# A change to a kernel

A Trainium2 kernel in Tile for eight cores. Each change is traced through the code before it is run; then its result is given, and at the end why.

## The inputs

From the reference program:

~~~python
kernel_name = 'mk_flamingo_gated_d1_seqx_r2_9602ef'
~~~

The reference program's inputs, by name, type and shape, before any split over the cores:

~~~text
x: bfloat16 [4, 1024, 1024]
ctx_1024: bfloat16 [4, 1024, 512]
g_xattn: bfloat16 [1]
g_ffn: bfloat16 [1]
L0_xattn_Wq: bfloat16 [128, 512]
L0_xattn_bq: bfloat16 [128]
L0_xattn_Wk: bfloat16 [128, 512]
L0_xattn_bk: bfloat16 [128]
L0_ffn_W: bfloat16 [1024, 1024]
L0_ffn_b: bfloat16 [1024]
L0_ffn_lora_A: bfloat16 [8, 16, 1024]
L0_ffn_lora_B: bfloat16 [8, 1024, 16]
L0_ffn_gate_w: bfloat16 [8, 1024]
L0_ffn_gate_b: bfloat16 [8]
~~~

## The kernel

This version passes the check below.

~~~python
import concourse.bass as bass
import concourse.tile as tile
from concourse import mybir
from concourse.libnrt import (
    PhysicalAddress,
    get_dma_mask_from_physical,
    logical_to_physical_core_id,
)
from concourse.masks import make_identity
BF = mybir.dt.bfloat16
F32 = mybir.dt.float32
F32R = mybir.dt.float32r
ALU = mybir.AluOpType
ACTF = mybir.ActivationFunctionType
AX = mybir.AxisListType
POOL = mybir.EngineType.Pool
def input_shard_spec():
    bat = ("core_a", "core_b")
    all8 = ("core_a", "core_b", "hbm")
    return {
        "x": (bat, "hbm", None),
        "ctx_1024": (bat, "hbm", None),
        "L0_ffn_W": (all8, None),
        "L0_ffn_lora_A": (all8, None, None),
        "L0_ffn_lora_B": (None, all8, None),
        "L0_ffn_gate_w": (all8, None),
    }
def _bcast(ap, n):
    return ap.rearrange("(o d) -> o d", o=1).to_broadcast([128, n])
def kernel(tc, ins, outs):
    nc = tc.nc
    out = outs[0]
    x, ctx = ins["x"], ins["ctx_1024"]
    AW = 18
    PB = 8 * AW
    pieces = [(0, 0, 512), (0, 512, 512)]
    pieces += [(lt, 256 * j, 256) for lt in (1, 2, 3) for j in range(4)]
    NP = len(pieces)
    with (
        tc.sbuf_pool(name="const", bufs=1) as cp,
        tc.sbuf_pool(name="work", bufs=2) as wp,
        tc.sbuf_pool(name="small", bufs=4) as sp,
        tc.psum_pool(name="pst", bufs=2) as pst,
    ):
        KT_own = cp.tile([128, 512], F32R, name="KT_own")
        KT_sib = cp.tile([128, 512], F32R, name="KT_sib")
        PT_own = [cp.tile([128, 2, 8, 128], BF, name=f"PT_own{i}") for i in range(2)]
        PT_sib = [cp.tile([128, 2, 8, 128], BF, name=f"PT_sib{i}") for i in range(2)]
        payw = cp.tile([128, 1024], BF, name="payw")
        payb = cp.tile([128, PB + 128], BF, name="payb")
        WT = cp.tile([128, 8, 1024], BF, name="WT")
        LT = cp.tile([128, 8, PB + 128], BF, name="LT")
        ots = [cp.tile([128, pieces[i][2]], BF, name=f"ot{i}") for i in range(NP)]
        recv = [cp.tile([128, 7, pieces[i][2]], BF, name=f"recv{i}") for i in range(NP)]
        nc.scalar.preload_act_table_set("natural_log_exp_and_others")
        ctx_sb = cp.tile([128, 4, 512], BF, name="ctx_sb")
        ctx_v = ctx.rearrange("b (t p) c -> p (b t) c", p=128)
        wqk = cp.tile([128, 2, 512], BF, name="wqk")
        bqk = cp.tile([128, 2], BF, name="bqk")
        gts = cp.tile([128, 2], BF, name="gts")
        x_sb = cp.tile([128, 4, 2, 512], BF, name="x_sb")
        W_sb = cp.tile([128, 1024], BF, name="W_sb")
        ag = cp.tile([17, 1024], BF, name="ag")
        lb = cp.tile([128, 8, 16], BF, name="lb")
        b_sb = cp.tile([128, 1024], BF, name="b_sb")
        gb_sb = cp.tile([128, 8], BF, name="gb_sb")
        ident = cp.tile([128, 128], BF, name="ident")
        warm = cp.tile([128, 512], BF, name="warm")
        one = cp.tile([128, 1], F32, name="one")
        eps = cp.tile([128, 1], F32, name="eps")
        iota8 = cp.tile([128, 8], mybir.dt.uint32, name="iota8")
        bg = cp.tile([128, 1024], F32, name="bg")
        x1 = [cp.tile([128, 1024], F32, name=f"x1_{i}") for i in range(4)]
        wT = cp.tile([128, 2, 4, 128], BF, name="wT")
        cT = cp.tile([128, 2, 4, 256], BF, name="cT")
        QT = cp.tile([128, 512], F32R, name="QT")
        bqf = cp.tile([128, 2], F32, name="bqf")
        th = cp.tile([128, 2], F32, name="th")
        ng1 = cp.tile([128, 1], F32, name="ng1")
        xT = cp.tile([128, 4, 8, 128], BF, name="xT")
        payb_f = payb[:, 0:PB].rearrange("p (q f) -> p q f", q=8)
        nc.scalar.dma_start(wqk[:, 0], ins["L0_xattn_Wk"][:, :])
        for i in range(2):
            nc.sync.dma_start(ctx_sb[:, 2 * i : 2 * i + 2], ctx_v[:, 2 * i : 2 * i + 2])
        with nc.allow_non_contiguous_dma("bias columns"):
            nc.scalar.dma_start(bqk[:, 0:1], ins["L0_xattn_bk"].rearrange("(d o) -> d o", o=1))
        nc.scalar.dma_start(wqk[:, 1], ins["L0_xattn_Wq"][:, :])
        nc.scalar.dma_start(gts[:, 0:1], _bcast(ins["g_xattn"], 1))
        nc.scalar.dma_start(gts[:, 1:2], _bcast(ins["g_ffn"], 1))
        make_identity(nc, ident[:])
        with nc.allow_non_contiguous_dma("bias columns"):
            nc.gpsimd.dma_start(bqk[:, 1:2], ins["L0_xattn_bq"].rearrange("(d o) -> d o", o=1))
        pid_sp = nc.sync.partition_id()
        h_sp = pid_sp % 2
        x_v = x.rearrange("b (t p) c -> p (b t) c", p=128)
        def load_x(eng, h, u):
            for j in range(2):
                off = h * 512 if j == 0 else 512 - h * 512
                eng.dma_start(x_sb[:, 2 * u : 2 * u + 2, j, :], x_v[:, 2 * u : 2 * u + 2, bass.ds(off, 512)])
        load_x(nc.sync, h_sp, 0)
        nc.sync.dma_start(W_sb[:], ins["L0_ffn_W"][:, :])
        nc.sync.dma_start(lb[:], ins["L0_ffn_lora_B"].rearrange("e o r -> o e r"))
        nc.sync.dma_start(ag[0:16], ins["L0_ffn_lora_A"].rearrange("e r d -> (e r) d"))
        nc.sync.dma_start(ag[16:17], ins["L0_ffn_gate_w"][:, :])
        nc.vector.memset(warm[:], 0.0)
        nc.vector.memset(eps[:], 1e-5)
        nc.vector.memset(one[:], 1.0)
        nc.vector.memset(payb_f[:, :, 17:18], 0.0)
        order = {mybir.EngineType.PE, mybir.EngineType.Activation, mybir.EngineType.DVE, POOL, mybir.EngineType.SP}
        with (
            tc.collective(
                replica_groups=[list(range(8))],
                shared_outs=[KT_sib[:], WT[:], LT[:]] + [t[:] for t in PT_sib] + [t[:] for t in recv],
                sems=6 + NP,
            ) as cc,
            tc.manual_schedule(engines=order),
        ):
            s_w, s_k, s_p0, s_p1, s_l, s_b = cc.sems[:6]
            s_out = cc.sems[6:]
            def route(arm, t):
                me = arm.logical % 8
                ph = logical_to_physical_core_id(
                    arm.logical - me + t, arm.node_id_4, trn_type="TRN2"
                )
                pa = PhysicalAddress.from_phys(ph, node_id=arm.node_id_4)
                return pa, get_dma_mask_from_physical(arm.pa.phys, ph)
            def send_sib(dst, src, sem):
                counts = set()
                for arm in tc.SwitchCoreId([POOL]):
                    pa, mask = route(arm, (arm.logical % 8) ^ 1)
                    cc.remote_dma(
                        dst, src, remote_sem=sem, pid=pa.pnc, routing_id=pa.rid, dma_engine_mask=mask
                    )
                    counts.add(mask.bit_count())
                (n,) = counts
                return n
            def send_out(i, src):
                for arm in tc.SwitchCoreId([POOL]):
                    me = arm.logical % 8
                    if me == 0:
                        total = 0
                        for r in range(1, 8):
                            ph = logical_to_physical_core_id(
                                arm.logical + r, arm.node_id_4, trn_type="TRN2"
                            )
                            total += get_dma_mask_from_physical(ph, arm.pa.phys).bit_count()
                        cc.wait_inc(s_out[i], total, acquire=[recv[i][:]])
                    else:
                        pa, mask = route(arm, 0)
                        cc.remote_dma(
                            recv[i][:, me - 1],
                            src,
                            remote_sem=s_out[i],
                            pid=pa.pnc,
                            routing_id=pa.rid,
                            dma_engine_mask=mask,
                            local_sem=s_l,
                        )
                        if i == NP - 1:
                            cc.wait_inc(
                                s_l,
                                NP * mask.bit_count(),
                                acquire_for_writing=[t[:] for t in ots],
                                block_collective=True,
                            )
            h_dve = nc.vector.partition_id() % 2
            h_pool = nc.gpsimd.partition_id() % 2
            def w_t(j, eng):
                pw = pst.tile([128, 4, 128], BF, name="tp")
                for c in range(4):
                    nc.tensor.transpose(pw[:, c], wqk[:, j, c * 128 : (c + 1) * 128], ident[:])
                if eng == 0:
                    nc.vector.tensor_copy(wT[:, j], pw[:])
                else:
                    nc.scalar.copy(wT[:, j], pw[:])
            def c_t(g):
                for h in range(2):
                    pc = pss.tile([128, 2, 2, 128], BF, name="ct")
                    for t in range(2):
                        for c in range(2):
                            cc_ = (2 * h + c) * 128
                            nc.tensor.transpose(pc[:, c, t], ctx_sb[:, 2 * g + t, cc_ : cc_ + 128], ident[:])
                    nc.vector.tensor_copy(cT[:, g, 2 * h : 2 * h + 2], pc[:].rearrange("p c t n -> p c (t n)"))
            def proj(pk, j, src, dst, g, eng):
                for c in range(4):
                    nc.tensor.matmul(pk[:], wT[:, j, c], src(c), start=(c == 0), stop=(c == 3))
                d = dst[:, g * 256 : (g + 1) * 256]
                if eng == 0:
                    nc.vector.tensor_scalar(
                        out=d, in0=pk[:], scalar1=bqf[:, j : j + 1], scalar2=None, op0=ALU.add
                    )
                else:
                    nc.scalar.activation(d, pk[:], ACTF.Identity, bias=bqf[:, j : j + 1], scale=1.0)
            def proj_k(g):
                pk = psm.tile([128, 256], F32, name="mm")
                proj(pk, 0, lambda c: cT[:, g, c], KT_own, g, 0)
            def proj_q(g):
                pk = pss.tile([128, 256], F32, name="ct")
                proj(pk, 1, lambda c: cT[:, g, c], QT, g, g)
            def pay_w():
                pwt = pst.tile([128, 8, 128], BF, name="tp")
                for q in range(8):
                    nc.tensor.transpose(pwt[:, q], W_sb[:, q * 128 : (q + 1) * 128], ident[:])
                return pwt
            def pay_t():
                pt = pst.tile([128, 272], BF, name="tp")
                pag = pt[:, 0:144].rearrange("p (q f) -> p q f", q=8)
                for q in range(8):
                    nc.tensor.transpose(pag[:, q, 0:17], ag[:, q * 128 : (q + 1) * 128], ident[0:17, 0:17])
                nc.tensor.transpose(pt[:, 144:272], lb[:].rearrange("p e r -> p (e r)"), ident[:])
                return pag, pt[:, 144:272]
            def x_t(j, u):
                pt = pst.tile([128, 2, 4, 128], BF, name="tp")
                for t in range(2):
                    for k in range(4):
                        nc.tensor.transpose(
                            pt[:, t, k], x_sb[:, 2 * u + t, j, k * 128 : (k + 1) * 128], ident[:]
                        )
                return pt
            def x_e(j, u, pt, eng):
                dst = xT[:, 2 * u : 2 * u + 2, 4 * j : 4 * j + 4]
                if eng == 0:
                    nc.vector.tensor_copy(dst, pt)
                else:
                    nc.scalar.copy(dst, pt)
            with (
                tc.psum_pool(name="pss", bufs=4, reuse_waits="tile") as pss,
                tc.psum_pool(name="psk", bufs=2, reuse_waits="tile") as psm,
            ):
                wps = psm.tile([128, 512], F32, name="mm")
                for i in range(5):
                    nc.tensor.matmul(wps[:], warm[:, 0:128], warm[:], start=True, stop=True)
                c_t(0)
                w_t(0, 1)
                nc.vector.tensor_copy(bqf[:, 0:1], bqk[:, 0:1])
                c_t(1)
                proj_k(0)
                w_t(1, 1)
                proj_k(1)
                n_p = send_sib(KT_sib[:], KT_own[:], s_k)
                nc.scalar.activation(th[:], gts[:], ACTF.Exp, scale=2.0)
                nc.vector.tensor_copy(bqf[:, 1:2], bqk[:, 1:2])
                nc.vector.tensor_scalar_add(th[:], th[:], 1.0)
                nc.vector.reciprocal(th[:], th[:])
                x00 = x_t(0, 0)
                x_e(0, 0, x00[:], 1)
                proj_q(0)
                nc.vector.tensor_scalar(out=th[:], in0=th[:], scalar1=-2.0, scalar2=1.0, op0=ALU.mult, op1=ALU.add)
                proj_q(1)
                x10 = x_t(1, 0)
                load_x(nc.gpsimd, h_pool, 1)
                cc.wait_inc(s_k, n_p, acquire=[KT_sib[:]])
            def pay_evac_w(pwt):
                nc.scalar.activation(payw[:].rearrange("p (q f) -> p q f", q=8), pwt[:], ACTF.Copy, scale=th[:, 1:2])
            def pay_evac_t(pag, plb):
                nc.scalar.copy(payb_f[:, :, 0:17], pag[:, :, 0:17])
                nc.scalar.activation(payb[:, PB : PB + 128], plb, ACTF.Copy, scale=th[:, 1:2])
            def pay_send(dst, src, sem):
                return cc.remote_dma_broadcast_einops(
                    dst[:], src[:], remote_sem=sem, repeat="R p f -> S p R f"
                )
            def xm_mm(lt, j, pm, gs=(0, 1), ks=range(8)):
                PT = (PT_own, PT_sib)[j]
                for g in gs:
                    for k in ks:
                        nc.tensor.matmul(
                            pm[:, g * 256 : (g + 1) * 256].rearrange("p (a b) -> p a b", a=2),
                            xT[:, lt, k],
                            PT[g][:, :, (k + 4 * j) % 8],
                            start=(k == 0),
                            stop=(k == 7),
                        )
            xmv, xrs = {}, {}
            def x_mean_act(lt):
                mv = sp.tile([128, 2], F32, name="mva")
                scr = wp.tile([128, 1024], BF, name="x1n")
                nc.scalar.activation(
                    scr[:], x_sb[:, lt].rearrange("p a b -> p (a b)"), ACTF.Copy, scale=-1.0 / 1024,
                    accum_out=mv[:, 1:2],
                )
                xmv[lt] = mv
            def x_var_act(lt):
                mv = xmv[lt]
                ss = sp.tile([128, 1], F32, name="ss")
                scr = wp.tile([128, 1024], BF, name="x1n")
                nc.scalar.activation(
                    scr[:], x_sb[:, lt].rearrange("p a b -> p (a b)"), ACTF.Square, bias=mv[:, 1:2],
                    scale=1.0, accum_out=ss[:],
                )
                rs = sp.tile([128, 1], F32, name="rsa")
                nc.scalar.activation(rs[:], ss[:], ACTF.Ln, bias=eps[:], scale=1.0 / 1024)
                nc.scalar.activation(rs[:], rs[:], ACTF.Exp, scale=-0.5)
                nc.scalar.activation(mv[:, 0:1], mv[:, 1:2], ACTF.Copy, scale=-1.0)
                xrs[lt] = rs
            def stats(src, tag):
                st = sp.tile([128, 2, 6], F32, name="st" + tag)
                for j in range(2):
                    nc.vector.bn_stats(st[:, j], src[:, 512 * j : 512 * j + 512])
                mv = sp.tile([128, 2], F32, name="mv" + tag)
                nc.vector.bn_aggr(mv[:], st[:].rearrange("p a b -> p (a b)"))
                rs = sp.tile([128, 1], F32, name="rs" + tag)
                nc.scalar.activation(rs[:], mv[:, 1:2], ACTF.Ln, bias=eps[:], scale=1.0)
                nc.scalar.activation(rs[:], rs[:], ACTF.Exp, scale=-0.5)
                return mv, rs
            xnb, st1, x1bs, X1Ts, xgTs, xst, lns = {}, {}, {}, {}, {}, {}, {}
            def x_stats(lt):
                xmv[lt], xrs[lt] = stats(x_sb[:, lt].rearrange("p a b -> p (a b)"), "x")
            def x_bn(lt, j):
                if j == 0:
                    xst[lt] = sp.tile([128, 2, 6], F32, name="stx")
                nc.vector.bn_stats(xst[lt][:, j], x_sb[:, lt, j])
            def x_bn_end(lt):
                mv = sp.tile([128, 2], F32, name="mvx")
                nc.vector.bn_aggr(mv[:], xst[lt][:].rearrange("p a b -> p (a b)"))
                rs = sp.tile([128, 1], F32, name="rsx")
                nc.scalar.activation(rs[:], mv[:, 1:2], ACTF.Ln, bias=eps[:], scale=1.0)
                nc.scalar.activation(rs[:], rs[:], ACTF.Exp, scale=-0.5)
                xmv[lt], xrs[lt] = mv, rs
            def xm_ev_half(lt, j, g, pm, mid=None):
                c0 = h_dve * 512 if j == 0 else 512 - h_dve * 512
                cols = bass.ds(c0 + 256 * g, 256)
                sl = slice(256 * g, 256 * g + 256)
                nc.vector.scalar_tensor_tensor(
                    out=x1[lt][:, cols], in0=pm[:, sl], scalar=xrs[lt][:], in1=x_sb[:, lt, j, sl],
                    op0=ALU.mult, op1=ALU.add,
                )
                if mid:
                    mid()
                nc.vector.bn_stats(st1[lt][:, j + g], x1[lt][:, cols])
            def xm_ev(lt, j, pm):
                cols = bass.ds(h_dve * 512 if j == 0 else 512 - h_dve * 512, 512)
                nc.vector.scalar_tensor_tensor(
                    out=x1[lt][:, cols], in0=pm, scalar=xrs[lt][:], in1=x_sb[:, lt, j], op0=ALU.mult, op1=ALU.add
                )
                if j == 0:
                    st1[lt] = sp.tile([128, 3 if lt == 3 else 2, 6], F32, name=f"st1_{lt}", bufs=1)
                nc.vector.bn_stats(st1[lt][:, j], x1[lt][:, cols])
            with tc.psum_pool(name="psb", bufs=3, reuse_waits="tile") as psb:
                pes, nms, Ps, sms, pts = {}, {}, {}, {}, {}
                def e_own(qt):
                    pes[qt] = psb.tile([128, 2, 512], F32, name="big")
                    q0 = QT[:, qt * 128 : (qt + 1) * 128]
                    nc.tensor.matmul(pes[qt][:, 0], q0, KT_own[:], start=True, stop=True)
                def e_sib(qt):
                    q0 = QT[:, qt * 128 : (qt + 1) * 128]
                    nc.tensor.matmul(pes[qt][:, 1], q0, KT_sib[:], start=True, stop=True)
                def mx_own(qt):
                    nms[qt] = sp.tile([128, 2], F32, name="nm")
                    nc.vector.tensor_reduce(
                        out=nms[qt][:, 0:1], in_=pes[qt][:, 0], axis=AX.X, op=ALU.max, negate=True
                    )
                def mx_sib(qt):
                    nc.vector.tensor_reduce(
                        out=nms[qt][:, 1:2], in_=pes[qt][:, 1], axis=AX.X, op=ALU.max, negate=True
                    )
                def comb(qt):
                    (nc.vector if qt < 2 else nc.gpsimd).tensor_scalar(
                        out=nms[qt][:, 0:1], in0=nms[qt][:, 0:1], scalar1=nms[qt][:, 1:2], scalar2=None, op0=ALU.min
                    )
                def mx_all(qt):
                    nms[qt] = sp.tile([128, 2], F32, name="nm")
                    nc.vector.tensor_reduce(
                        out=nms[qt][:, 0:1], in_=pes[qt][:], axis=AX.XY, op=ALU.max, negate=True
                    )
                def exp(qt):
                    P = wp.tile([128, 1024], BF, name="P" if qt < 2 else "x1n")
                    sm = sp.tile([128, 1], F32, name="sm")
                    nc.scalar.activation(
                        P[:], pes[qt][:].rearrange("p a b -> p (a b)"), ACTF.Exp, bias=nms[qt][:, 0:1], scale=1.0,
                        accum_out=sm[:],
                    )
                    Ps[qt], sms[qt] = P, sm
                def nrm(qt):
                    nc.vector.tensor_scalar(
                        out=Ps[qt][:], in0=Ps[qt][:], scalar1=sms[qt][:], scalar2=th[:, 0:1],
                        op0=ALU.mult, op1=ALU.mult,
                    )
                def rcp(qt):
                    sc = sp.tile([128, 1], F32, name="sc")
                    nc.vector.reciprocal(sc[:], sms[qt][:])
                    sms[qt] = sc
                def p_t(qt, pt=None):
                    if pt is None:
                        pt = pst.tile([128, 8, 128], BF, name="tp")
                    for k in range(8):
                        nc.tensor.transpose(pt[:, k], Ps[qt][:, k * 128 : (k + 1) * 128], ident[:])
                    pts[qt] = pt[:, 0:8]
                def p_e(qt, eng):
                    dst = PT_own[qt // 2][:, qt % 2]
                    if eng == 0:
                        nc.vector.tensor_copy(dst, pts[qt])
                    else:
                        nc.scalar.copy(dst, pts[qt])
                def diag(qt):
                    dg = sp.tile([128, 128], BF, name="dg")
                    nc.vector.tensor_scalar(
                        out=dg[:], in0=ident[:], scalar1=sms[qt][:], scalar2=th[:, 0:1], op0=ALU.mult, op1=ALU.mult
                    )
                    return dg
                def p_d(qt, dg, dst, k0, n):
                    for k in range(n):
                        nc.tensor.matmul(
                            dst[:, k], Ps[qt][:, (k0 + k) * 128 : (k0 + k + 1) * 128], dg[:], start=True, stop=True
                        )
                e_own(0)
                mx_own(0)
                e_own(1)
                mx_own(1)
                x_e(1, 0, x10[:], 1)
                e_own(2)
                pwt = pay_w()
                pay_evac_w(pwt)
                n_w = pay_send(WT, payw, s_w)
                e_sib(0)
                mx_sib(0)
                comb(0)
                e_sib(1)
                mx_sib(1)
                comb(1)
                e_sib(2)
                mx_all(2)
                wps = pst.tile([128, 512], F32, name="tp")
                for i in range(5):
                    nc.tensor.matmul(wps[:], warm[:, 0:128], warm[:], start=True, stop=True)
                exp(0)
                exp(1)
                e_own(3)
                e_sib(3)
                mx_all(3)
                exp(2)
                rcp(0)
                rcp(1)
                nrm(1)
                xu = psb.tile([128, 2, 2, 4, 128], BF, name="big")
                for j in range(2):
                    for t in range(2):
                        for k in range(4):
                            nc.tensor.transpose(
                                xu[:, j, t, k], x_sb[:, 2 + t, j, k * 128 : (k + 1) * 128], ident[:]
                            )
                p_t(1)
                nrm(0)
                p_t(0)
                rcp(2)
                exp(3)
                p2 = psb.tile([128, 8, 128], F32, name="big")
                p_d(2, diag(2), p2, 0, 8)
                rcp(3)
                dg3 = diag(3)
                p_e(0, 0)
                p_e(1, 1)
                send_sib(PT_sib[0][:], PT_own[0][:], s_p0)
                p3b = pst.tile([128, 4, 128], F32, name="tp")
                p3a = pst.tile([128, 4, 128], F32, name="tp")
                pmb = psb.tile([128, 2, 512], F32, name="big")
                xm_mm(0, 0, pmb[:, 0], (0,), range(0, 4))
                p_d(3, dg3, p3b, 4, 4)
                nc.scalar.copy(PT_own[1][:, 0], p2[:])
                p_d(3, dg3, p3a, 0, 4)
                xm_mm(0, 0, pmb[:, 0], (0,), range(4, 8))
                xm_mm(1, 0, pmb[:, 1], (0,))
                nc.vector.tensor_copy(PT_own[1][:, 1, 4:8], p3b[:])
                nc.scalar.copy(PT_own[1][:, 1, 0:4], p3a[:])
                send_sib(PT_sib[1][:], PT_own[1][:], s_p1)
                nc.vector.tensor_scalar(out=ng1[:], in0=th[:, 0:1], scalar1=-1.0, scalar2=None, op0=ALU.mult)
                x_bn(0, 0)
                x_bn(0, 1)
                x_e(0, 1, xu[:, 0], 1)
                x_e(1, 1, xu[:, 1], 1)
                x_bn_end(0)
                x_bn(1, 0)
                x_bn(1, 1)
                x_bn_end(1)
                xm_mm(0, 0, pmb[:, 0], (1,))
                xm_mm(1, 0, pmb[:, 1], (1,))
                xm_ev(0, 0, pmb[:, 0])
                xm_ev(1, 0, pmb[:, 1])
            cc.wait_inc(s_p0, n_p, acquire=[PT_sib[0][:]])
            cc.wait_inc(s_p1, n_p, acquire=[PT_sib[1][:]])
            cc.wait_inc(s_w, n_w, acquire=[WT[:]])
            def xm(lt, j):
                pm = psm.tile([128, 512], F32, name="mm")
                xm_mm(lt, j, pm)
                xm_ev(lt, j, pm[:])
            def ln_a(lt, engs):
                mv = sp.tile([128, 2], F32, name="mv1")
                nc.vector.bn_aggr(mv[:], st1[lt][:].rearrange("p a b -> p (a b)"))
                rs = sp.tile([128, 1], F32, name="rs1")
                nc.scalar.activation(rs[:], mv[:, 1:2], ACTF.Ln, bias=eps[:], scale=1.0)
                nc.scalar.activation(rs[:], rs[:], ACTF.Exp, scale=-0.5)
                nb = sp.tile([128, 1], F32, name="nb")
                nc.gpsimd.tensor_scalar(
                    out=nb[:], in0=xmv[lt][:, 0:1], scalar1=xrs[lt][:], scalar2=ng1[:], op0=ALU.mult, op1=ALU.mult
                )
                xnb[lt] = nb
                nm = None
                if 1 in engs and lt == 1:
                    nm = sp.tile([128, 1], F32, name="nm1")
                    nc.gpsimd.tensor_scalar(
                        out=nm[:], in0=mv[:, 0:1], scalar1=rs[:], scalar2=-1.0, op0=ALU.mult, op1=ALU.mult
                    )
                lns[lt] = (mv, rs, nm, engs)
            def ln(lt, engs):
                ln_a(lt, engs)
                ln_b(lt)
            def ln_b(lt, mid=None):
                mv, rs, nm, engs = lns[lt]
                if 1 in engs and nm is None:
                    nm = sp.tile([128, 1], F32, name="nm1")
                    nc.vector.tensor_scalar(
                        out=nm[:], in0=mv[:, 0:1], scalar1=rs[:], scalar2=-1.0, op0=ALU.mult, op1=ALU.mult
                    )
                if mid:
                    mid()
                x1n = wp.tile([128, 1024], BF, name="x1n")
                x1b = cp.tile([128, 1024], F32, name=f"x1b{lt}")
                st1[lt] = (x1n,)
                x1bs[lt] = x1b
                for j in range(2):
                    dst, src = x1n[:, 512 * j : 512 * j + 512], x1[lt][:, 512 * j : 512 * j + 512]
                    if engs[j] == 0:
                        nc.vector.tensor_scalar(
                            out=dst, in0=src, scalar1=mv[:, 0:1], scalar2=rs[:], op0=ALU.subtract, op1=ALU.mult
                        )
                    else:
                        nc.scalar.activation(dst, src, ACTF.Identity, bias=nm[:], scale=rs[:])
            def addb(lt):
                nc.gpsimd.tensor_tensor(out=x1bs[lt][:], in0=x1[lt][:], in1=bg[:], op=ALU.add)
            def x1_t(lt, engs, mid=None):
                X1T = wp.tile([128, 8, 128], BF, name="X1T")
                for j in range(2):
                    if j == 1 and mid:
                        mid()
                    pt = pst.tile([128, 4, 128], BF, name="tp")
                    for k in range(4):
                        kk = 4 * j + k
                        nc.tensor.transpose(pt[:, k], st1[lt][0][:, kk * 128 : (kk + 1) * 128], ident[:])
                    if engs[j] == 1:
                        nc.scalar.copy(X1T[:, 4 * j : 4 * j + 4], pt[:])
                    else:
                        nc.vector.tensor_copy(X1T[:, 4 * j : 4 * j + 4], pt[:])
                X1Ts[lt] = X1T
            def xa(lt):
                xa_a(lt)
                xa_b(lt)
            def xa_a(lt):
                pxa = pso.tile([128, 8, 17], F32, name="pxa", bufs=1)
                for k in range(8):
                    nc.tensor.matmul(
                        pxa[:], X1Ts[lt][:, k], LT[:, :, k * AW : k * AW + 17], start=(k == 0), stop=(k == 7)
                    )
                lg = sp.tile([128, 8], F32, name="lg")
                nc.vector.tensor_tensor(out=lg[:], in0=pxa[:, :, 16], in1=gb_sb[:], op=ALU.add)
                m8 = sp.tile([128, 8], F32, name="m8")
                i8 = sp.tile([128, 8], mybir.dt.uint32, name="i8")
                nc.vector.max_with_indices(m8[:], i8[:], lg[:])
                mk = sp.tile([128, 2, 8], F32, name="mk")
                nc.vector.tensor_tensor(
                    out=mk[:], in0=iota8[:].unsqueeze(1).to_broadcast([128, 2, 8]),
                    in1=i8[:, 0:2].unsqueeze(2).to_broadcast([128, 2, 8]), op=ALU.is_equal,
                )
                e = sp.tile([128, 1], F32, name="e")
                nc.scalar.activation(e[:], m8[:, 0:1], ACTF.Exp, bias=m8[:, 1:2], scale=-1.0)
                den = sp.tile([128, 1], F32, name="den")
                nc.scalar.activation(den[:], e[:], ACTF.Ln, bias=one[:], scale=1.0)
                nc.scalar.activation(den[:], den[:], ACTF.Exp, scale=-1.0)
                ga = sp.tile([128, 8], F32, name="ga")
                nc.vector.scalar_tensor_tensor(
                    out=ga[:], in0=mk[:, 1], scalar=e[:], in1=mk[:, 0], op0=ALU.mult, op1=ALU.add
                )
                xgTs[lt] = (pxa, den, ga)
            def xa_b(lt):
                pxa, den, ga = xgTs[lt]
                xg = sp.tile([128, 8, 16], BF, name="xg")
                nc.vector.scalar_tensor_tensor(
                    out=xg[:], in0=pxa[:, :, 0:16], scalar=den[:],
                    in1=ga[:].unsqueeze(2).to_broadcast([128, 8, 16]), op0=ALU.mult, op1=ALU.mult,
                )
                xgTs[lt] = xg
            def xg_t(lt, eng=1):
                pg = pst.tile([128, 128], BF, name="tp")
                nc.tensor.transpose(pg[:], xgTs[lt][:].rearrange("p e r -> p (e r)"), ident[:])
                xgT = sp.tile([128, 128], BF, name="xgT")
                if eng == 1:
                    nc.scalar.copy(xgT[:], pg[:])
                else:
                    nc.vector.tensor_copy(xgT[:], pg[:])
                xgTs[lt] = xgT
            pos = {}
            def w_mm(i, ks=range(8), pool=None):
                lt, c0, cw = pieces[i]
                r0, nr = c0 // 128, cw // 128
                if ks[0] == 0:
                    po = psm.tile([128, 512], F32, name="mm") if pool else pso.tile([128, 512], F32, name="po")
                    pos[i] = (po, po[:, 0:cw].rearrange("p (a b) -> p a b", a=nr))
                for k in ks:
                    nc.tensor.matmul(
                        pos[i][1], X1Ts[lt][:, k], WT[:, r0 : r0 + nr, k * 128 : (k + 1) * 128],
                        start=(k == 0), stop=False,
                    )
            def w_out(i, ev=True):
                lt, c0, cw = pieces[i]
                r0, nr = c0 // 128, cw // 128
                nc.tensor.matmul(pos[i][1], xgTs[lt][:], LT[:, r0 : r0 + nr, PB : PB + 128], start=False, stop=True)
                if ev:
                    w_ev(i)
            def w_ev(i):
                lt, c0, cw = pieces[i]
                ot = ots[i]
                nc.vector.scalar_tensor_tensor(
                    out=ot[:], in0=pos[i][0][:, 0:cw], scalar=xnb[lt][:], in1=x1bs[lt][:, c0 : c0 + cw],
                    op0=ALU.add, op1=ALU.add,
                )
                send_out(i, ot[:])
                ov = out.rearrange("b (h t p) c -> t p (b h) c", h=2, p=128)[lt]
                cols = slice(c0, c0 + cw)
                nc.sync.dma_start(ov[:, 0, cols], ot[:], cond=(pid_sp == 0))
                nc.sync.dma_start(ov[:, 1:8, cols], recv[i][:], cond=(pid_sp == 0))
            with (
                tc.psum_pool(name="psm", bufs=2, reuse_waits="tile") as psm,
                tc.psum_pool(name="pso", bufs=3, reuse_waits="tile") as pso,
            ):
                plds = pay_t()
                pay_evac_t(*plds)
                n_b = pay_send(LT, payb, s_b)
                nc.gpsimd.dma_start(b_sb[:], _bcast(ins["L0_ffn_b"], 1024))
                nc.gpsimd.dma_start(gb_sb[:], _bcast(ins["L0_ffn_gate_b"], 8))
                nc.gpsimd.iota(
                    iota8[:], [[1, 8]], base=0, channel_multiplier=0, allow_small_or_imprecise_dtypes=True
                )
                nc.gpsimd.tensor_scalar(
                    out=bg[:], in0=b_sb[:], scalar1=th[:, 1:2], scalar2=0.0, op0=ALU.mult, op1=ALU.add
                )
                cc.wait_inc(s_b, n_b, acquire=[LT[:]])
                x_mean_act(3)
                x_var_act(3)
                pm0 = pso.tile([128, 512], F32, name="po")
                xm_mm(0, 1, pm0, (0,))
                pm1 = pso.tile([128, 512], F32, name="po")
                xm_mm(1, 1, pm1, (0,))
                xm_mm(0, 1, pm0, (1,))
                xm_ev(0, 1, pm0[:])
                ln_a(0, (0, 1))
                x_bn(2, 0)
                ln_b(0)
                addb(0)
                xm_mm(1, 1, pm1, (1,))
                xm_ev(1, 1, pm1[:])
                pm2 = psm.tile([128, 512], F32, name="mm")
                xm_mm(2, 0, pm2)
                pm3 = psm.tile([128, 512], F32, name="mm")
                x1_t(0, (1, 1), lambda: xm_mm(3, 0, pm3, (0,), range(0, 4)))
                ln_a(1, (0, 1))
                x_bn(2, 1)
                x_bn_end(2)
                xm_mm(3, 0, pm3, (0,), range(4, 8))
                xa(0)
                ln_b(1)
                addb(1)
                xm_ev(2, 0, pm2[:])
                w_mm(0)
                w_mm(1, range(0, 1))
                xg_t(0)
                w_mm(1, range(1, 3))
                w_out(0)
                x1_t(1, (1, 1))
                w_mm(1, range(3, 8))
                w_out(1)
                xa(1)
                xm_mm(3, 0, pm3, (1,))
                xm_ev(3, 0, pm3[:])
                pm2 = psm.tile([128, 512], F32, name="mm")
                xm_mm(2, 1, pm2)
                xg_t(1)
                xm_ev(2, 1, pm2[:])
                ln_a(2, (1, 0))
                w_mm(2)
                w_out(2)
                w_mm(3)
                ln_b(2)
                w_out(3)
                addb(2)
                w_mm(4)
                w_out(4)
                x1_t(2, (1, 0))
                pm3 = psm.tile([128, 512], F32, name="mm")
                xm_mm(3, 1, pm3, (0,))
                xm_ev_half(3, 1, 0, pm3)
                xa_a(2)
                pm2 = psm.tile([128, 512], F32, name="mm")
                xm_mm(3, 1, pm2, (1,))
                w_mm(5)
                w_out(5, False)
                xm_ev_half(3, 1, 1, pm2, lambda: xa_b(2))
                w_ev(5)
                w_mm(6, range(0, 1))
                xg_t(2)
                ln_a(3, (0, 1))
                w_mm(6, range(1, 8))
                w_out(6, False)
                ln_b(3, lambda: w_ev(6))
                addb(3)
                w_mm(7)
                w_out(7)
                w_mm(8, range(0, 2))
                x1_t(3, (1, 0))
                w_mm(8, range(2, 8))
                w_out(8)
                xa_a(3)
                w_mm(9)
                w_out(9)
                xa_b(3)
                w_mm(10)
                xg_t(3)
                w_mm(11, range(0, 4))
                w_out(10)
                w_mm(11, range(4, 8))
                w_out(11)
                w_mm(12)
                w_out(12)
                w_mm(13, pool=1)
                w_out(13)
~~~

## The check

Each version is built for the chip and then run in the instruction-level simulator with its race detector on. The run must end, and the outputs must be finite and agree with the reference within bounds. A version can fail by a data race, a semaphore race, a deadlock, NaN or inf, wrong values, a read of memory that it has not written, or a refusal by the build. The simulator fills memory that was never written with NaN and refuses most reads of bytes that still belong to an earlier tile. Tile gives a tile its slot at its first write; tiles of one tag take their slots in the order in which the code first writes them, while other ready work may be reordered; a deadlock over slots is found when the kernel is built.

## Change 1, to the kernel above

~~~diff
--- before.py
+++ after.py
@@ -370,14 +370,17 @@
                         accum_out=sm[:],
                     )
                     Ps[qt], sms[qt] = P, sm
-                def nrm(qt):
-                    nc.vector.tensor_scalar(
+                def nrm(qt, eng=None):
+                    (eng or nc.vector).tensor_scalar(
                         out=Ps[qt][:], in0=Ps[qt][:], scalar1=sms[qt][:], scalar2=th[:, 0:1],
                         op0=ALU.mult, op1=ALU.mult,
                     )
-                def rcp(qt):
+                def rcp(qt, eng=None):
                     sc = sp.tile([128, 1], F32, name="sc")
-                    nc.vector.reciprocal(sc[:], sms[qt][:])
+                    if eng is None:
+                        nc.vector.reciprocal(sc[:], sms[qt][:])
+                    else:
+                        eng.tensor_tensor(out=sc[:], in0=one[:], in1=sms[qt][:], op=ALU.divide)
                     sms[qt] = sc
                 def p_t(qt, pt=None):
                     if pt is None:
@@ -423,12 +426,13 @@
                 for i in range(5):
                     nc.tensor.matmul(wps[:], warm[:, 0:128], warm[:], start=True, stop=True)
                 exp(0)
+                rcp(0, nc.gpsimd)
+                nrm(0, nc.gpsimd)
                 exp(1)
                 e_own(3)
                 e_sib(3)
                 mx_all(3)
                 exp(2)
-                rcp(0)
                 rcp(1)
                 nrm(1)
                 xu = psb.tile([128, 2, 2, 4, 128], BF, name="big")
@@ -438,17 +442,16 @@
                             nc.tensor.transpose(
                                 xu[:, j, t, k], x_sb[:, 2 + t, j, k * 128 : (k + 1) * 128], ident[:]
                             )
+                p_t(0)
                 p_t(1)
-                nrm(0)
-                p_t(0)
                 rcp(2)
                 exp(3)
                 p2 = psb.tile([128, 8, 128], F32, name="big")
                 p_d(2, diag(2), p2, 0, 8)
                 rcp(3)
                 dg3 = diag(3)
-                p_e(0, 0)
-                p_e(1, 1)
+                p_e(0, 1)
+                p_e(1, 0)
                 send_sib(PT_sib[0][:], PT_own[0][:], s_p0)
                 p3b = pst.tile([128, 4, 128], F32, name="tp")
                 p3a = pst.tile([128, 4, 128], F32, name="tp")
~~~

### Trace

1. The diff, in order.
   - Hunk 1a: `nrm(qt, eng=None)` can issue its in-place bf16 `tensor_scalar` over `Ps[qt]` on another engine.
   - Hunk 1b: `rcp(qt, eng=None)` gains a second form, `tensor_tensor(out=sc, in0=one, in1=sms[qt], op=ALU.divide)`. It touches tag "sc" of `sp`.
   - Hunk 2: `rcp(0)` and `nrm(0)` move to right after `exp(0)`, on GpSimd. The DVE `rcp(0)` line is removed.
   - Hunk 3a: the DVE `nrm(0)` is removed, and `p_t(0)` now precedes `p_t(1)`. This touches tag "tp" of `pst`.
   - Hunk 3b: `p_e(0, 1)` and `p_e(1, 0)` swap the ACT and DVE roles.

2. Name binding in `rcp(0, nc.gpsimd)`. `exp(0)` ends with `Ps[qt], sms[qt] = P, sm`, so `sms[0]` is the `accum_out` tile when `rcp` runs. `rcp` reads it, writes `sc`, then rebinds `sms[0] = sc`. `nrm(0)` follows and takes `scalar1=sms[0]`, the reciprocal. A later second `rcp(0)` would invert it back, but the diff deletes the old line. The remaining calls are `rcp(1)`, `rcp(2)` and `rcp(3)`, once each, and `nrm(1)` takes DVE through `eng or nc.vector`. The scaling is applied exactly once per tile.

3. Who writes the new operands before their first read? `one` is `[128, 1]` F32, filled by `nc.vector.memset(one[:], 1.0)` before the collective opens. `th` ends in `-2.0*x + 1.0` on DVE, emitted in the earlier psum block, so `th[:, 0:1]` holds its final value in trace order before `nrm(0)`. `sm` comes from ACT in `exp(0)`. All three are cross-engine reads of tracked tiles, and Tile generates those semaphores. Nothing is read unwritten.

4. Are the operands legal on GpSimd? `one`, `sm`, `sc`, `th` and `Ps[0]` all come from `cp`, `sp` or `wp`, which are SBUF pools. The Trainium skill's GPSIMD page forbids PSUM to this engine, and none of these tiles is there. Shapes of the divide are `[128,1]` throughout, all F32. The `tensor_scalar` form with two pointer scalars already appears on GpSimd for `nb` (`scalar1=xrs[lt][:], scalar2=ng1[:]`), so its operand form is exercised; here both scalars are F32 and the stream is bf16. Is `ALU.divide` accepted in a GpSimd `tensor_tensor`? The Trainium skill does not say. The printed lines contain no other divide to compare with, so this remains an open legality risk without evidence of a refusal.

5. GpSimd after GpSimd: `nrm(0)` reads `sc` right after the divide writes it. The skill warns that consecutive Pool instructions do not synchronize the eight cores. Each core owns 16 fixed partitions, though, and `sc[p]` is consumed only by partition p, so the writer and reader of each value are the same core. Tile also tracks the read-after-write. The in-place access pattern of `nrm` is identical for input and output, so each element is read and replaced at its own address.

6. Is the GpSimd queue order able to block itself under `manual_schedule`? Its relevant sequence is: the `KT_sib` send, the two-part `load_x`, `wait_inc(s_k)`, `pay_send(WT...)`, divide, `nrm(0)`, then the `PT_sib[0]` send. The divide waits for `exp(0)`, which needs `comb(0)`, hence `mx_sib(0)`, hence `e_sib(0)`, hence `KT_sib`. The wait for `KT_sib` is earlier on GpSimd, and the sibling's matching send precedes its own wait. `pay_send(WT...)` needs `payw`, which ACT makes in `pay_evac_w` before `exp(0)`. No item in front of the divide depends on anything behind it, so no cycle starts here.

7. Slots of "tp" (two). In first-write order: `w_t(0)` A, `w_t(1)` B, `x00` A, `x10` B, `pwt` A, `wps` B, `p_t(0)` A, `p_t(1)` B, `p3b` A, `p3a` B. `p_t(0)` needs `pwt` released, by ACT `pay_evac_w`. `p_t(1)` needs `wps` released, which has only PE writers. `p3b` needs `p_e(0)` on ACT; `p3a` needs `p_e(1)` on DVE. Can ACT reach `p_e(0)` before PE stalls on `p3b`? ACT runs `exp(0)`, `exp(1)`, `exp(2)`, `exp(3)`, `p_e(0)`. `exp(3)` needs `mx_all(3)`, which needs `e_own(3)` and `e_sib(3)`; both precede `p_t(0)` on PE. `p_e(0)` then needs only `p_t(0)`, and PE issues that well before `p3b`.

8. DVE side: `mx_all(3)`, `rcp(1)`, `nrm(1)`, `rcp(2)`, `diag(2)`, `rcp(3)`, `diag(3)`, `p_e(1)`. After `mx_all(3)` these wait on ACT exponents 1, 2, 3 and then on `p_t(1)` from PE. PE between `p_t(1)` and `p3b` runs `p_d(2)`, which needs `diag(2)` and is ahead of `p_e(1)` on DVE, and `xm_mm(0, 0, ..., range(0, 4))`, which needs `PT_own[0]` from both evacuations. Neither evacuation waits on `p_d(2)`. The chain is acyclic.

9. Slots of "big" (three): `pes[0]`, `pes[1]`, `pes[2]`, then `pes[3]` on the first, `xu` on the second, `p2` on the third, and `pmb` on the first again. The releases are `exp(0)`, `exp(1)`, `exp(2)`, `exp(3)`. `exp(0)` frees PSUM without waiting for the GpSimd work, since that touches only SBUF. Tag "P" has two slots and only `P0`, `P1`; "sc" has four for four reciprocals. The first writes of "sc" remain 0, 1, 2, 3 in code order.

10. Swapped evacuations. `pts` is keyed by `qt`, and `dst = PT_own[0][:, qt % 2]`, so the swap changes engine only: ACT fills index 0 from slot A, DVE fills index 1 from slot B. Two live PSUM tiles never share a bank, so an ACT/DVE collision does not arise. `send_sib(PT_sib[0][:], PT_own[0][:], s_p0)` reads both halves and depended on one ACT and one DVE writer before; it still does. Semaphore counts `n_p`, `n_w` and `n_b` are unaltered.

11. Values: 1/sum by divide in fp32, then times `th`, then rounding to bf16, is the same product as before. GpSimd contention with DVE for the shared SBUF ports costs time only.

12. Weighing: no race, cycle, stale read or changed arithmetic was found. The riskiest new access is PE's `p_t(0)` reading `Ps[0]` after the GpSimd in-place write; it is closed by `nrm(0, nc.gpsimd)` being traced before `p_t(0)` on the same tracked tile. The residual risk is a build refusal of the GpSimd divide, with deadlock a distant second. The forecast is a pass.

Verdict before the run: it passes the check (chance of passing: 86 in 100).

### Result

The version was refused by the build.

~~~text
AssertionError: tensor_tensor on nc.gpsimd: divide with in0 dt.float32, in1 dt.float32 and out dt.float32 has no Pool-engine datapath: with a floating-point out the Pool engine runs only pow, or add, subtract and mult on floating-point inputs (neuron-cc: NCC_IBIR766 "the Pool engine only supports pow/add/subtract/mult for float TensorTensor", or NCC_IXCG966 / NCC_IXCG083 when in0 is a 32- or 64-bit integer); use nc.vector.tensor_tensor
~~~

## Trying a fix

The build stops at `tensor_tensor` on `nc.gpsimd`: `divide` with float32 `in0`, `in1` and `out` has no datapath on the Pool engine, which for a floating-point `out` runs only pow, add, subtract and mult. The line is `eng.tensor_tensor(out=sc[:], in0=one[:], in1=sms[qt][:], op=ALU.divide)`, new in `rcp` and reached by `rcp(0, nc.gpsimd)`. Step 4 left this legality open rather than settling it. To keep the reciprocal on GpSimd, a repair must supply 1/sum with a listed operation. Raising `sms[qt]` to the power -1 does so, and needs an exponent tile of -1.0 written before use. Moving the reciprocal back to `nc.vector`, as the message suggests, would give up the offload. No other GpSimd `tensor_tensor` divides; `addb` adds.

~~~diff
--- before.py
+++ after.py
@@ -68,4 +68,5 @@
         warm = cp.tile([128, 512], BF, name="warm")
         one = cp.tile([128, 1], F32, name="one")
+        neg = cp.tile([128, 1], F32, name="neg")
         eps = cp.tile([128, 1], F32, name="eps")
         iota8 = cp.tile([128, 8], mybir.dt.uint32, name="iota8")
@@ -106,4 +107,5 @@
         nc.vector.memset(eps[:], 1e-5)
         nc.vector.memset(one[:], 1.0)
+        nc.vector.memset(neg[:], -1.0)
         nc.vector.memset(payb_f[:, :, 17:18], 0.0)
         order = {mybir.EngineType.PE, mybir.EngineType.Activation, mybir.EngineType.DVE, POOL, mybir.EngineType.SP}
@@ -381,5 +383,5 @@
                         nc.vector.reciprocal(sc[:], sms[qt][:])
                     else:
-                        eng.tensor_tensor(out=sc[:], in0=one[:], in1=sms[qt][:], op=ALU.divide)
+                        eng.tensor_tensor(out=sc[:], in0=sms[qt][:], in1=neg[:], op=ALU.pow)
                     sms[qt] = sc
                 def p_t(qt, pt=None):
~~~

`pow` is in the message's own list, and all three operands stay float32, `[128, 1]` and in SBUF. The sum of exponentials is positive and about 1 or more, since the row maximum is subtracted, so its power -1 is finite. `neg` is written on DVE before the collective and adds one small tile. The remaining risks are a further refusal, of `nrm(0)` in bf16 on GpSimd, or an ordering fault that the refusal hid. Both look small. Chance of passing: 88 in 100.

The patched version passed the check.

The pass confirms that the build accepts `ALU.pow` on float32 GpSimd operands and that the outputs stay within bounds; the patched version was not run on a chip. It does not show that the results are bit-equal to the former reciprocal's. The patch cures the fault for the check: the illegal operation is gone, and the reciprocal stays on GpSimd. It costs one `[128, 1]` tile and one memset, and gives up no part of the change.

## Why change 1 failed

The rule that decides the case comes from the build's message: the Pool engine accepts a short list of ALU operations in a floating-point `tensor_tensor`, and divide is not on it. Before the change, `rcp` used only `nc.vector.reciprocal(sc[:], sms[qt][:])`, so GpSimd was never asked to divide. Slots, semaphores and values play no part in the refusal.

On a chip. The build refuses this version, so no program exists and nothing reaches a chip.

The trace in hindsight. Step 4 stood at the right line and asked the right question: "Is `ALU.divide` accepted in a GpSimd `tensor_tensor`?" It left it as "an open legality risk without evidence of a refusal", and step 12 then forecast a pass. The legality of operand memory and shapes was taken to carry most of the legality of the operation.

The printed code gave a hint, though no proof. Before the change its only GpSimd `tensor_tensor` was `addb`, with `op=ALU.add`. The GpSimd `tensor_scalar` calls that are made use mult and add; the min in `comb` would go to GpSimd only for `qt` of 2 or more, and `comb` is called with 0 and 1. Every reciprocal of the softmax sum was on `nc.vector`. The `nb` call cited in step 4 vouches for the operand form of `nrm`, not for the divide.

Step 6 is also wrong in listing `wait_inc(s_k)` as an item of the GpSimd queue. By default `cc.wait_inc` executes nothing and holds no engine; this core's later accesses to `KT_sib` wait. The conclusion that no cycle starts there does not depend on it, and the patched version, which keeps that order, passed.

To carry over. When an operation moves to GpSimd in another form, check the triple of engine, instruction and ALU operation, not only memory and shape: a float `tensor_tensor` there takes pow, add, subtract or mult, and divide is refused.
